# Post-attention residual, statistics and aggregation step of the VectorE program in the hand-synchronised layer kernel

A Trainium2 kernel in raw Bass for eight cores, reviewed for correctness before it was run.

## The reference

~~~python
import numpy as np
import jax
import jax.numpy as jnp
def _softmax(x, axis=-1):
    return jax.nn.softmax(x, axis=axis)
def _gelu(x):
    return jax.nn.gelu(x, approximate=True)
def _silu(x):
    return jax.nn.silu(x)
def _sigmoid(x):
    return jax.nn.sigmoid(x)
def _layernorm(x, axis=-1, eps=1e-5):
    m = jnp.mean(x, axis=axis, keepdims=True)
    v = jnp.var(x, axis=axis, keepdims=True)
    return (x - m) / jnp.sqrt(v + eps)
def _scatter_add(tgt, idx, src, axis=0):
    return tgt.at[idx].add(src)
def _segment_sum(src, seg, n):
    return jax.ops.segment_sum(src, seg, n)
kernel_name = 'mk_seq_postln_d1_jaxref_1024_7c282a'
def setup_inputs(seed: int = 0):
    np.random.seed(seed)
    _w = jnp.asarray
    def _L0_attn_setup():
        import jax, jax.numpy as jnp
        import numpy as np
        DIM = 1024
        NUM_HEADS = 16
        NUM_KV_HEADS = 2
        HEAD_DIM = DIM // NUM_HEADS
        REPEATS = NUM_HEADS // NUM_KV_HEADS
        WINDOW = 256
        HALF = WINDOW // 2
        BATCH, SEQ = (2, 2048)
        key = jax.random.key(seed)
        ks = jax.random.split(key, 9)
        sc = 1.0 / np.sqrt(DIM)
        return {'x': jax.random.normal(ks[0], (BATCH, SEQ, DIM), jnp.float32), 'Wq': jax.random.normal(ks[1], (DIM, NUM_HEADS * HEAD_DIM), jnp.float32) * sc, 'bq': jax.random.normal(ks[2], (NUM_HEADS * HEAD_DIM,), jnp.float32) * 0.01, 'Wk': jax.random.normal(ks[3], (DIM, NUM_KV_HEADS * HEAD_DIM), jnp.float32) * sc, 'bk': jax.random.normal(ks[4], (NUM_KV_HEADS * HEAD_DIM,), jnp.float32) * 0.01, 'Wv': jax.random.normal(ks[5], (DIM, NUM_KV_HEADS * HEAD_DIM), jnp.float32) * sc, 'bv': jax.random.normal(ks[6], (NUM_KV_HEADS * HEAD_DIM,), jnp.float32) * 0.01, 'Wo': jax.random.normal(ks[7], (DIM, DIM), jnp.float32) * sc, 'bo': jax.random.normal(ks[8], (DIM,), jnp.float32) * 0.01}
    _L0_attn_in = _L0_attn_setup()
    def _L0_ffn_setup():
        import jax, jax.numpy as jnp
        import numpy as np
        OUT_FEATURES = 512
        IN_FEATURES = 512
        def _unfold_tt(G1, G2):
            W = jnp.einsum('abcd,cefg->abefdg', G1, G2)
            return W.reshape(OUT_FEATURES, IN_FEATURES)
        key = jax.random.key(seed)
        ks = jax.random.split(key, 5)
        std = np.sqrt(2.0 / IN_FEATURES).astype(np.float32)
        x = jax.random.normal(ks[0], (8, 4096, 2 * IN_FEATURES), dtype=jnp.float32)
        G1_R = jax.random.uniform(ks[1], (1, 32, 4, 32), jnp.float32, -std, std)
        G2_R = jax.random.uniform(ks[2], (4, 16, 1, 16), jnp.float32, -std, std)
        G1_I = jax.random.uniform(ks[3], (1, 32, 4, 32), jnp.float32, -std, std)
        G2_I = jax.random.uniform(ks[4], (4, 16, 1, 16), jnp.float32, -std, std)
        bias_real = jnp.zeros((OUT_FEATURES,), jnp.float32)
        bias_imag = jnp.zeros((OUT_FEATURES,), jnp.float32)
        return {'x': x, 'G1_R': G1_R, 'G2_R': G2_R, 'G1_I': G1_I, 'G2_I': G2_I, 'bias_real': bias_real, 'bias_imag': bias_imag}
    _L0_ffn_in = _L0_ffn_setup()
    _d = {
        "L0_attn_x": _L0_attn_in["x"],
        "L0_attn_Wq": _L0_attn_in["Wq"],
        "L0_attn_bq": _L0_attn_in["bq"],
        "L0_attn_Wk": _L0_attn_in["Wk"],
        "L0_attn_bk": _L0_attn_in["bk"],
        "L0_attn_Wv": _L0_attn_in["Wv"],
        "L0_attn_bv": _L0_attn_in["bv"],
        "L0_attn_Wo": _L0_attn_in["Wo"],
        "L0_attn_bo": _L0_attn_in["bo"],
        "L0_ffn_G1_R": _L0_ffn_in["G1_R"],
        "L0_ffn_G2_R": _L0_ffn_in["G2_R"],
        "L0_ffn_G1_I": _L0_ffn_in["G1_I"],
        "L0_ffn_G2_I": _L0_ffn_in["G2_I"],
        "L0_ffn_bias_real": _L0_ffn_in["bias_real"],
        "L0_ffn_bias_imag": _L0_ffn_in["bias_imag"],
    }
    _x0 = _d["L0_attn_x"]
    _d["L0_attn_x"] = jax.random.normal(jax.random.fold_in(jax.random.key(seed), 1), (16, 2048, 1024), dtype=_x0.dtype)
    del _x0
    return _d
def reference(L0_attn_x, L0_attn_Wq, L0_attn_bq, L0_attn_Wk, L0_attn_bk, L0_attn_Wv, L0_attn_bv, L0_attn_Wo, L0_attn_bo, L0_ffn_G1_R, L0_ffn_G2_R, L0_ffn_G1_I, L0_ffn_G2_I, L0_ffn_bias_real, L0_ffn_bias_imag):
    def _L0_attn_ref(x, Wq, bq, Wk, bk, Wv, bv, Wo, bo):
        import jax, jax.numpy as jnp
        import numpy as np
        DIM = 1024
        NUM_HEADS = 16
        NUM_KV_HEADS = 2
        HEAD_DIM = DIM // NUM_HEADS
        REPEATS = NUM_HEADS // NUM_KV_HEADS
        WINDOW = 256
        HALF = WINDOW // 2
        BATCH, SEQ = (2, 2048)
        b, s, _ = x.shape
        q = (x @ Wq + bq).reshape(b, s, NUM_HEADS, HEAD_DIM).transpose(0, 2, 1, 3)
        k = (x @ Wk + bk).reshape(b, s, NUM_KV_HEADS, HEAD_DIM).transpose(0, 2, 1, 3)
        v = (x @ Wv + bv).reshape(b, s, NUM_KV_HEADS, HEAD_DIM).transpose(0, 2, 1, 3)
        kp = jnp.pad(k, ((0, 0), (0, 0), (HALF, HALF), (0, 0)))
        vp = jnp.pad(v, ((0, 0), (0, 0), (HALF, HALF), (0, 0)))
        idx = jnp.arange(s)[:, None] + jnp.arange(WINDOW)[None, :]
        k_win = kp[:, :, idx]
        v_win = vp[:, :, idx]
        qg = q.reshape(b, NUM_KV_HEADS, REPEATS, s, HEAD_DIM)
        scores = jnp.einsum('bgrsd,bgswd->bgrsw', qg, k_win)
        probs = jax.nn.softmax(scores, axis=-1)
        out = jnp.einsum('bgrsw,bgswd->bgrsd', probs, v_win)
        out = out.reshape(b, NUM_HEADS, s, HEAD_DIM).transpose(0, 2, 1, 3).reshape(b, s, DIM)
        return out @ Wo + bo
    def _L0_ffn_ref(x, G1_R, G2_R, G1_I, G2_I, bias_real, bias_imag):
        import jax, jax.numpy as jnp
        import numpy as np
        OUT_FEATURES = 512
        IN_FEATURES = 512
        def _unfold_tt(G1, G2):
            W = jnp.einsum('abcd,cefg->abefdg', G1, G2)
            return W.reshape(OUT_FEATURES, IN_FEATURES)
        W_real = _unfold_tt(G1_R, G2_R)
        W_imag = _unfold_tt(G1_I, G2_I)
        x_real, x_imag = jnp.split(x, 2, axis=-1)
        out_real = x_real @ W_real.T - x_imag @ W_imag.T + bias_real
        out_imag = x_real @ W_imag.T + x_imag @ W_real.T + bias_imag
        return jnp.concatenate([out_real, out_imag], axis=-1)
    x = L0_attn_x
    x = _layernorm(x + _L0_attn_ref(x, L0_attn_Wq, L0_attn_bq, L0_attn_Wk, L0_attn_bk, L0_attn_Wv, L0_attn_bv, L0_attn_Wo, L0_attn_bo), axis=-1)
    x = _layernorm(x + _L0_ffn_ref(x, L0_ffn_G1_R, L0_ffn_G2_R, L0_ffn_G1_I, L0_ffn_G2_I, L0_ffn_bias_real, L0_ffn_bias_imag), axis=-1)
    return x
~~~

## The kernel before

This version failed with a data race:

~~~text
RaceCondition: Single-core race (core 0)
READ(xr) without proper synchronization with prior op WRITE(xr) which is DVE instruction #35, but this READ is only synchronized with DVE instructions through #33.
Prior Instruction I-6895 : DVE TensorTensor out=[dt.float32@xr_set+512:[[4096, 128], [1, 512]]] in=[dt.float32@pW1_set:[[512, 128], [1, 512]], dt.float32@xr_set+512:[[4096, 128], [1, 512]]] op=AluOpType.add  update:S[dve_w]++1
Current Instruction I-6897 : DVE BNStats out=[dt.float32@st1_set+6:[[12, 128], [1, 6]]] in=[dt.float32@xr_set+512:[[4096, 128], [1, 512]]]  update:S[dve_st]++1
~~~

~~~python
import numpy as np
import ml_dtypes
import concourse.bass as bass
import concourse.mybir as mybir
from concourse.ap import AP
from concourse.bass_utils import run_bass_kernel_spmd
F32 = mybir.dt.float32
BF16 = mybir.dt.bfloat16
AF = mybir.ActivationFunctionType
ALU = mybir.AluOpType
D = 1024
NT = 32
SEQT = 16
NG = 8
EPS = 1e-5
SHIFT = -32.0
KTW = 18 * 128
VBW = 18 * 130
PAIRS = [(0, 0), (0, 1), (2, 0), (2, 1), (1, 0), (1, 1)]
EXPOS = {0: 0, 2: 2048, 1: 4096}
def build_nc():
    nc = bass.Bass("TRN2", target_bir_lowering=False)
    def dram_in(name, shape, dt=F32):
        return nc.dram_tensor(name, shape, dt, kind="ExternalInput").ap()
    x_d = dram_in("x", [NT * 128, D])
    wq_d = dram_in("wq", [D, D])
    bq_d = dram_in("bq", [128, 8])
    wk_d = dram_in("wk", [D, 128])
    bk_d = dram_in("bk", [128, 1])
    wv_d = dram_in("wv", [D, 128])
    bv_d = dram_in("bv", [128])
    wo_d = dram_in("wo", [D, D])
    bo_d = dram_in("bo", [D])
    g1_d = [dram_in("g1r", [128, 32]), dram_in("g1i", [128, 32])]
    g2_d = [dram_in("g2r", [4, 256]), dram_in("g2i", [4, 256])]
    beta_d = dram_in("beta", [D])
    ident_d = dram_in("ident", [128, 128], BF16)
    mask_d = dram_in("mask", [128, 256], BF16)
    dmask_d = dram_in("dmask", [128, 512], BF16)
    y_d = nc.dram_tensor("y", [NT * 128, D], F32, kind="ExternalOutput").ap()
    def sb(name, cols, dt):
        return nc.alloc_sbuf_tensor(name, [128, cols], dt).ap()
    wq_sb = sb("wq_sb", 8192, BF16)
    wo_sb = sb("wo_sb", 8192, BF16)
    wk_sb = sb("wk_sb", 1024, BF16)
    wv_sb = sb("wv_sb", 1024, BF16)
    wrt = sb("wrt", 2048, BF16)
    wit = sb("wit", 2048, BF16)
    witn = sb("witn", 2048, BF16)
    x_bf = sb("x_bf", 4 * D, BF16)
    XT = sb("XT", 2 * 4096, BF16)
    QT = sb("QT", 2 * 4096, BF16)
    KT = sb("KT", 2 * KTW, BF16)
    VB = sb("VB", 2 * VBW, BF16)
    EX = sb("EX", 2 * 6144, BF16)
    attn = sb("attn", 2 * D, BF16)
    attnT = sb("attnT", 2 * D, BF16)
    xr = sb("xr", 4 * D, F32)
    x1 = sb("x1", 2 * D, BF16)
    x1T = sb("x1T", 2 * D, BF16)
    xb = sb("xb", 4 * D, F32)
    Rrec = sb("Rrec", 16, F32)
    st1 = sb("st1", 12, F32)
    st2 = sb("st2", 12, F32)
    mv1 = sb("mv1", 4, F32)
    mv2 = sb("mv2", 4, F32)
    ln1 = sb("ln1", 2, F32)
    ln2 = sb("ln2", 2, F32)
    rs1 = sb("rs1", 2, F32)
    rs2 = sb("rs2", 2, F32)
    bq_sb = sb("bq_sb", 8, F32)
    bk_sb = sb("bk_sb", 1, F32)
    bv_b = sb("bv_b", 128, F32)
    bo_b = sb("bo_b", D, F32)
    beta_b = sb("beta_b", D, F32)
    shift = sb("shift", 1, F32)
    eps = sb("eps", 1, F32)
    ident = sb("ident_s", 128, BF16)
    mask = sb("mask_s", 256, BF16)
    dmask = sb("dmask_s", 512, BF16)
    g1b = sb("g1b", 64, BF16)
    g2b = sb("g2b", 512, BF16)
    gexp = sb("gexp", 8192, BF16)
    pS = nc.alloc_psum_tensor("pS", [128, 1024], F32).ap()
    pA = nc.alloc_psum_tensor("pA", [128, 1024], F32).ap()
    pT = nc.alloc_psum_tensor("pT", [128, 1024], BF16).ap()
    pW = [nc.alloc_psum_tensor(f"pW{i}", [128, 512], F32).ap() for i in range(3)]
    def ap(base, offset, dims):
        return AP(base.tensor, offset, dims)
    def sem(name):
        return nc.alloc_semaphore(name)
    d_const = sem("d_const")
    d_gates = sem("d_gates")
    d_wkv = sem("d_wkv")
    d_wq = [sem("d_wq0"), sem("d_wq1")]
    d_wo = sem("d_wo")
    d_xbf = [sem(f"d_xbf{i}") for i in range(4)]
    d_xr = [sem(f"d_xr{i}") for i in range(4)]
    d_y = [sem(f"d_y{i}") for i in range(4)]
    pe_w = sem("pe_w")
    pe_t = sem("pe_t")
    pe_s = sem("pe_s")
    pe_a = sem("pe_a")
    act_w = sem("act_w")
    act_e = sem("act_e")
    act_ln = sem("act_ln")
    act_r1 = sem("act_r1")
    act_r2 = sem("act_r2")
    dve_i = sem("dve_i")
    dve_g = sem("dve_g")
    dve_w = sem("dve_w")
    dve_t = sem("dve_t")
    dve_m = sem("dve_m")
    dve_n = sem("dve_n")
    dve_rc = sem("dve_rc")
    dve_st = sem("dve_st")
    dve_v1 = sem("dve_v1")
    dve_v2 = sem("dve_v2")
    dve_x1 = sem("dve_x1")
    dve_o = sem("dve_o")
    gp_i = sem("gp_i")
    gp_r = sem("gp_r")
    gp_b = sem("gp_b")
    wlist = [("G", n) for n in range(8)]
    wlist += [("K", 0), ("V", 0)] + [("Q", n) for n in range(8)]
    tlist = [("X", n) for n in range(8)]
    for i in range(NT + 2):
        g, j = i // 4, i % 4
        qkv = g + 1 < NG
        if qkv:
            wlist.append(("Q", (g + 1) * 8 + 2 * j))
        if 0 <= i - 2:
            tlist.append(("1", i - 2))
        if qkv:
            wlist.append(("Q", (g + 1) * 8 + 2 * j + 1))
        if 0 <= i - 1 < NT:
            tlist.append(("A", i - 1))
        if 0 <= i - 2:
            wlist += [("F", 2 * (i - 2)), ("F", 2 * (i - 2) + 1)]
        if 0 <= i - 1 < NT:
            wlist += [("O", 2 * (i - 1)), ("O", 2 * (i - 1) + 1)]
        if qkv:
            if j == 0:
                wlist.append(("K", g + 1))
            wlist.append(("V", (g + 1) * 4 + j))
        if i + 8 < NT:
            tlist.append(("X", i + 8))
    wpos = {u: n for n, u in enumerate(wlist)}
    tpos = {u: n for n, u in enumerate(tlist)}
    by_act = ("G", "Q", "K")
    wempty = []
    n_act = n_dve = 0
    for u in wlist:
        if u[0] in by_act:
            n_act += 1
            wempty.append((act_w, n_act))
        else:
            n_dve += 1
            wempty.append((dve_w, n_dve))
    def emptied(u):
        return wempty[wpos[u]]
    def vready(t):
        return emptied(("V", 0 if t < 4 else t))
    def bank(u):
        return pW[wpos[u] % 3]
    with nc.Block() as blk:
        @blk.sync
        def _(sp):
            sp.dma_start(ident, ident_d).then_inc(d_const, 16)
            sp.dma_start(mask, mask_d).then_inc(d_const, 16)
            sp.dma_start(dmask, dmask_d).then_inc(d_const, 16)
            sp.dma_start(bq_sb, bq_d).then_inc(d_const, 16)
            sp.dma_start(bk_sb, bk_d).then_inc(d_const, 16)
            sp.dma_start(bv_b, ap(bv_d, 0, [[0, 128], [1, 128]])).then_inc(d_const, 16)
            sp.dma_start(bo_b, ap(bo_d, 0, [[0, 128], [1, D]])).then_inc(d_const, 16)
            sp.dma_start(beta_b, ap(beta_d, 0, [[0, 128], [1, D]])).then_inc(d_const, 16)
            for t in range(4):
                sp.dma_start(xr[:, t * D:(t + 1) * D], x_d[t * 128:(t + 1) * 128, :]).then_inc(d_xr[t], 16)
            for r in range(NT):
                t = r + 4
                if t < NT:
                    sp.wait_ge(dve_x1, r + 1)
                    sp.dma_start(xr[:, t % 4 * D:(t % 4 + 1) * D],
                                 x_d[t * 128:(t + 1) * 128, :]).then_inc(d_xr[t % 4], 16)
                sp.wait_ge(dve_o, r + 1)
                sp.dma_start(y_d[r * 128:(r + 1) * 128, :],
                             xb[:, r % 4 * D:(r % 4 + 1) * D]).then_inc(d_y[r % 4], 16)
            for s in range(4):
                sp.wait_ge(d_y[s], NT // 4 * 16)
        @blk.gpsimd
        def _(gp):
            for m in range(2):
                gp.dma_start(g1b[:, m * 32:(m + 1) * 32], g1_d[m]).then_inc(d_gates, 16)
                gp.dma_start(g2b[:, m * 256:(m + 1) * 256],
                             ap(g2_d[m], 0, [[256, 4], [0, 32], [1, 256]])).then_inc(d_gates, 16)
            def load_x(t):
                gp.dma_start(x_bf[:, t % 4 * D:(t % 4 + 1) * D],
                             x_d[t * 128:(t + 1) * 128, :]).then_inc(d_xbf[t % 4], 16)
            for t in range(4):
                load_x(t)
            gp.dma_start(ap(wk_sb, 0, [[1024, 128], [128, 8], [1, 128]]),
                         ap(wk_d, 0, [[128, 128], [128 * 128, 8], [1, 128]])).then_inc(d_wkv, 16)
            gp.dma_start(ap(wv_sb, 0, [[1024, 128], [128, 8], [1, 128]]),
                         ap(wv_d, 0, [[128, 128], [128 * 128, 8], [1, 128]])).then_inc(d_wkv, 16)
            for h in range(2):
                for c in range(8):
                    gp.dma_start(wq_sb[:, c * 1024 + h * 512:c * 1024 + (h + 1) * 512],
                                 wq_d[c * 128:(c + 1) * 128, h * 512:(h + 1) * 512]).then_inc(d_wq[h], 16)
            gp.memset(KT[:, 0:128], 0.0)
            gp.memset(KT[:, 17 * 128:19 * 128], 0.0)
            gp.memset(KT[:, 35 * 128:36 * 128], 0.0).then_inc(gp_i, 1)
            for t in range(4, 8):
                gp.wait_ge(pe_t, tpos[("X", t - 4)] + 1)
                load_x(t)
            for c in range(8):
                gp.dma_start(wo_sb[:, c * 1024:(c + 1) * 1024], wo_d[c * 128:(c + 1) * 128, :]).then_inc(d_wo, 16)
            for t in range(8, 12):
                gp.wait_ge(pe_t, tpos[("X", t - 4)] + 1)
                load_x(t)
            gp.wait_ge(d_const, 8 * 16)
            for i in range(NT + 2):
                t = i + 11
                if 12 <= t < NT:
                    gp.wait_ge(pe_t, tpos[("X", t - 4)] + 1)
                    load_x(t)
                if i < NT:
                    gp.wait_ge(d_xr[i % 4], (i // 4 + 1) * 16)
                    gp.tensor_tensor(xr[:, i % 4 * D:(i % 4 + 1) * D], xr[:, i % 4 * D:(i % 4 + 1) * D],
                                     bo_b, ALU.add).then_inc(gp_r, 1)
                r = i - 2
                if r >= 0:
                    gp.wait_ge(dve_x1, r + 1)
                    if r >= 4:
                        gp.wait_ge(d_y[r % 4], r // 4 * 16)
                    gp.tensor_tensor(xb[:, r % 4 * D:(r % 4 + 1) * D], x1[:, r % 2 * D:(r % 2 + 1) * D],
                                     beta_b, ALU.add).then_inc(gp_b, 1)
        @blk.tensor
        def _(pe):
            def take_w(u):
                n = wpos[u]
                if n >= 3:
                    pe.wait_ge(*wempty[n - 3])
                return pW[n % 3]
            def take_t(u):
                n = tpos[u]
                if n >= 1:
                    pe.wait_ge(dve_t, n)
            def gates(n):
                m, dc = n // 4, n % 4
                if dc == 0:
                    pe.wait_ge(dve_g, m + 1)
                p = take_w(("G", n))
                for e in range(16):
                    i = pe.matmul(p[:, e * 32:(e + 1) * 32],
                                  gexp[:, e * 512 + dc * 128:e * 512 + (dc + 1) * 128],
                                  g1b[:, m * 32:(m + 1) * 32], start=True, stop=True)
                i.then_inc(pe_w, 1)
            def xt(t):
                pe.wait_ge(d_xbf[t % 4], (t // 4 + 1) * 16)
                take_t(("X", t))
                for c in range(8):
                    i = pe.transpose(pT[:, c * 128:(c + 1) * 128],
                                     x_bf[:, t % 4 * D + c * 128:t % 4 * D + (c + 1) * 128], ident)
                i.then_inc(pe_t, 1)
            def rhs_x(g, c):
                return ap(XT, g % 2 * 4096 + c * 128, [[8192, 128], [1024, 4], [1, 128]])
            def k_proj(g):
                p = take_w(("K", g))
                for c in range(8):
                    i = pe.matmul(p, wk_sb[:, c * 128:(c + 1) * 128], rhs_x(g, c), start=c == 0, stop=c == 7)
                i.then_inc(pe_w, 1)
            def v_tile(p, col, t):
                for c in range(8):
                    i = pe.matmul(p[:, col:col + 128],
                                  XT[:, t // 4 % 2 * 4096 + t % 4 * 1024 + c * 128:
                                     t // 4 % 2 * 4096 + t % 4 * 1024 + (c + 1) * 128],
                                  wv_sb[:, c * 128:(c + 1) * 128], start=c == 0, stop=c == 7)
                return i
            def q_proj(n):
                g, t = n // 8, n % 8
                p = take_w(("Q", n))
                for c in range(8):
                    i = pe.matmul(p, wq_sb[:, c * 1024 + t * 128:c * 1024 + (t + 1) * 128], rhs_x(g, c),
                                  start=c == 0, stop=c == 7)
                i.then_inc(pe_w, 1)
            def scores(s, k):
                c, pair = PAIRS[k]
                n = 6 * s + k
                if n >= 1:
                    pe.wait_ge(act_e, n)
                b, sl = s // SEQT, s % SEQT
                for gq in range(2):
                    i = pe.matmul(pS[:, gq * 512:(gq + 1) * 512],
                                  KT[64 * gq:64 * gq + 64, b * KTW + (sl + c) * 128:b * KTW + (sl + c + 1) * 128],
                                  ap(QT, 64 * gq * 8192 + s // 4 % 2 * 4096 + pair * 2048 + s % 4 * 128,
                                     [[8192, 64], [512, 4], [1, 128]]),
                                  start=True, stop=True, tile_position=(64 * gq, 0))
                i.then_inc(pe_s, 1)
            def av(p, pair):
                b, sl = p // SEQT, p % SEQT
                if pair == 0:
                    pe.wait_ge(dve_m, 2 * p + 2)
                    pe.wait_ge(act_e, 6 * p + 6)
                    pe.wait_ge(*vready(min(p + 1, b * SEQT + SEQT - 1)))
                if 2 * p + pair >= 1:
                    pe.wait_ge(dve_n, 2 * p + pair)
                for gq in range(2):
                    for c in range(3):
                        for hh in range(4):
                            e0 = p % 2 * 6144 + EXPOS[c] + pair * 1024 + gq * 512 + hh * 128
                            v0 = b * VBW + (sl + c) * 130 + gq * 65
                            i = pe.matmul(pA[:, gq * 512 + hh * 65:gq * 512 + (hh + 1) * 65],
                                          EX[:, e0:e0 + 128], VB[:, v0:v0 + 65],
                                          start=c == 0 and hh == 0, stop=c == 2 and hh == 3)
                i.then_inc(pe_a, 1)
            def attn_t(p):
                pe.wait_ge(dve_n, 2 * p + 2)
                take_t(("A", p))
                for c in range(8):
                    i = pe.transpose(pT[:, c * 128:(c + 1) * 128],
                                     attn[:, p % 2 * D + c * 128:p % 2 * D + (c + 1) * 128], ident)
                i.then_inc(pe_t, 1)
            def x1_t(r):
                pe.wait_ge(dve_x1, r + 1)
                take_t(("1", r))
                for c in range(8):
                    i = pe.transpose(pT[:, c * 128:(c + 1) * 128],
                                     x1[:, r % 2 * D + c * 128:r % 2 * D + (c + 1) * 128], ident)
                i.then_inc(pe_t, 1)
            def ffn(r, half):
                if half == 0:
                    pe.wait_ge(dve_t, tpos[("1", r)] + 1)
                    if r == 0:
                        pe.wait_ge(*emptied(("G", 7)))
                        pe.wait_ge(dve_g, 6)
                p = take_w(("F", 2 * r + half))
                for c in range(8):
                    if half == 0:
                        w = wrt if c < 4 else witn
                    else:
                        w = wit if c < 4 else wrt
                    i = pe.matmul(p, x1T[:, r % 2 * D + c * 128:r % 2 * D + (c + 1) * 128],
                                  w[:, c % 4 * 512:(c % 4 + 1) * 512], start=c == 0, stop=c == 7)
                i.then_inc(pe_w, 1)
            def wo(p, half):
                if half == 0:
                    pe.wait_ge(dve_t, tpos[("A", p)] + 1)
                    if p == 0:
                        pe.wait_ge(d_wo, 8 * 16)
                ps = take_w(("O", 2 * p + half))
                for c in range(8):
                    i = pe.matmul(ps, attnT[:, p % 2 * D + c * 128:p % 2 * D + (c + 1) * 128],
                                  wo_sb[:, c * 1024 + half * 512:c * 1024 + (half + 1) * 512],
                                  start=c == 0, stop=c == 7)
                i.then_inc(pe_w, 1)
            pe.wait_ge(d_gates, 4 * 16)
            for n in range(8):
                gates(n)
            pe.wait_ge(d_const, 8 * 16)
            for t in range(4):
                xt(t)
            pe.wait_ge(d_wkv, 2 * 16)
            pe.wait_ge(dve_t, tpos[("X", 3)] + 1)
            k_proj(0)
            p = take_w(("V", 0))
            for t in range(4):
                i = v_tile(p, t * 128, t)
            i.then_inc(pe_w, 1)
            for t in range(4, 8):
                xt(t)
            for n in range(8):
                if n % 4 == 0:
                    pe.wait_ge(d_wq[n // 4], 8 * 16)
                q_proj(n)
            pe.wait_ge(dve_i, 1)
            pe.wait_ge(gp_i, 1)
            for s in range(NT + 2):
                p, r = s - 1, s - 2
                g, j = s // 4, s % 4
                qkv = g + 1 < NG
                if s < NT:
                    if j == 0:
                        pe.wait_ge(*emptied(("Q", g * 8 + 7)))
                    if s == 0 or j == 3 and s + 1 < NT:
                        pe.wait_ge(*emptied(("K", (s + 1) // 4)))
                    scores(s, 0)
                if 0 <= p < NT:
                    av(p, 0)
                if qkv:
                    if j == 0:
                        pe.wait_ge(dve_t, tpos[("X", (g + 1) * 4 + 3)] + 1)
                    q_proj((g + 1) * 8 + 2 * j)
                if s < NT:
                    scores(s, 1)
                if 0 <= p < NT:
                    av(p, 1)
                if r >= 0:
                    x1_t(r)
                if qkv:
                    q_proj((g + 1) * 8 + 2 * j + 1)
                if s < NT:
                    scores(s, 2)
                if 0 <= p < NT:
                    attn_t(p)
                if r >= 0:
                    ffn(r, 0)
                if s < NT:
                    scores(s, 3)
                if r >= 0:
                    ffn(r, 1)
                if s < NT:
                    scores(s, 4)
                if 0 <= p < NT:
                    wo(p, 0)
                if s < NT:
                    scores(s, 5)
                if 0 <= p < NT:
                    wo(p, 1)
                if qkv:
                    if j == 0:
                        k_proj(g + 1)
                    t = (g + 1) * 4 + j
                    v_tile(take_w(("V", t)), 0, t).then_inc(pe_w, 1)
                if s + 8 < NT:
                    xt(s + 8)
        @blk.scalar
        def _(act):
            def q_out(n):
                g, t = n // 8, n % 8
                act.wait_ge(pe_w, wpos[("Q", n)] + 1)
                if t == 0 and g >= 2:
                    act.wait_ge(pe_s, 6 * 4 * (g - 1))
                act.activation(QT[:, g % 2 * 4096 + t * 512:g % 2 * 4096 + (t + 1) * 512], bank(("Q", n)),
                               AF.Identity, bias=bq_sb[:, t:t + 1]).then_inc(act_w, 1)
            def k_out(g):
                act.wait_ge(pe_w, wpos[("K", g)] + 1)
                k0 = g // 4 * KTW + (g % 4 * 4 + 1) * 128
                act.activation(KT[:, k0:k0 + 512], bank(("K", g)), AF.Identity, bias=bk_sb).then_inc(act_w, 1)
            def ex(s, k):
                c, pair = PAIRS[k]
                act.wait_ge(pe_s, 6 * s + k + 1)
                if k == 0 and s >= 2:
                    act.wait_ge(pe_a, 2 * (s - 1))
                e0 = s % 2 * 6144 + EXPOS[c] + pair * 1024
                act.activation(EX[:, e0:e0 + 1024], pS, AF.Exp, bias=shift).then_inc(act_e, 1)
            def rstd(r, done, mv, ln, rs, out, n):
                act.wait_ge(done, r + 1)
                act.activation(ln[:, r % 2:r % 2 + 1], mv[:, r % 2 * 2 + 1:r % 2 * 2 + 2], AF.Ln,
                               bias=eps).then_inc(act_ln, 1)
                act.wait_ge(act_ln, n)
                act.activation(rs[:, r % 2:r % 2 + 1], ln[:, r % 2:r % 2 + 1], AF.Exp,
                               scale=-0.5).then_inc(out, 1)
            act.wait_ge(d_const, 8 * 16)
            act.wait_ge(dve_i, 1)
            for n in range(8):
                m, dc = n // 4, n % 4
                act.wait_ge(pe_w, wpos[("G", n)] + 1)
                dst = wrt if m == 0 else wit
                act.activation(ap(dst, dc * 512, [[2048, 128], [16, 32], [1, 16]]),
                               ap(bank(("G", n)), 0, [[512, 128], [1, 32], [32, 16]]),
                               AF.Copy).then_inc(act_w, 1)
            k_out(0)
            for n in range(8):
                q_out(n)
            n_ln = 0
            for s in range(NT + 2):
                p, r = s - 1, s - 2
                g, j = s // 4, s % 4
                qkv = g + 1 < NG
                if r >= 0:
                    n_ln += 1
                    rstd(r, dve_v1, mv1, ln1, rs1, act_r1, n_ln)
                if s < NT:
                    ex(s, 0)
                if qkv:
                    q_out((g + 1) * 8 + 2 * j)
                if s < NT:
                    ex(s, 1)
                if qkv:
                    q_out((g + 1) * 8 + 2 * j + 1)
                if s < NT:
                    ex(s, 2)
                    ex(s, 3)
                    ex(s, 4)
                if r >= 0:
                    n_ln += 1
                    rstd(r, dve_v2, mv2, ln2, rs2, act_r2, n_ln)
                if s < NT:
                    ex(s, 5)
                if qkv and j == 0:
                    k_out(g + 1)
        @blk.vector
        def _(v):
            n_st = 0
            def gate_products(m):
                v.wait_ge(d_gates, 4 * 16)
                v.wait_ge(d_const, 8 * 16)
                if m == 1:
                    v.wait_ge(pe_w, wpos[("G", 3)] + 1)
                v.tensor_tensor(ap(gexp, 0, [[8192, 128], [512, 16], [16, 32], [1, 16]]),
                                ap(g2b, m * 256, [[512, 128], [16, 16], [0, 32], [1, 16]]),
                                ap(dmask, 0, [[512, 128], [0, 16], [16, 32], [1, 16]]),
                                ALU.mult).then_inc(dve_g, 1)
            def x_out(t):
                v.wait_ge(pe_t, tpos[("X", t)] + 1)
                x0 = t // 4 % 2 * 4096 + t % 4 * 1024
                v.tensor_copy(XT[:, x0:x0 + 1024], pT).then_inc(dve_t, 1)
            def v_out(t, n):
                u = ("V", t)
                v.wait_ge(pe_w, wpos[u] + 1)
                v0 = t // SEQT * VBW + (t % SEQT + 1) * 130
                p = bank(u)
                v.tensor_tensor(ap(VB, v0, [[2 * VBW, 128], [130, n], [65, 2], [1, 64]]),
                                ap(p, 0, [[512, 128], [128, n], [64, 2], [1, 64]]),
                                ap(bv_b, 0, [[128, 128], [0, n], [64, 2], [1, 64]]),
                                ALU.add).then_inc(dve_w, 1)
            def masked(s, k):
                v.wait_ge(act_e, 6 * s + 2 * k + 2)
                e = ap(EX, s % 2 * 6144 + 2048 * k, [[2 * 6144, 128], [128, 16], [1, 128]])
                v.tensor_tensor(e, e, ap(mask, k * 128, [[256, 128], [0, 16], [1, 128]]),
                                ALU.mult).then_inc(dve_m, 1)
            def norm(p, pair):
                n = 2 * p + pair + 1
                v.wait_ge(pe_a, n)
                rec = Rrec[:, pair * 8:(pair + 1) * 8]
                v.reciprocal(ap(Rrec, pair * 8, [[16, 128], [4, 2], [1, 4]]),
                             ap(pA, 64, [[1024, 128], [512, 2], [65, 4]])).then_inc(dve_rc, 1)
                v.wait_ge(dve_rc, n)
                v.tensor_tensor(ap(attn, p % 2 * D + pair * 256, [[2 * D, 128], [512, 2], [64, 4], [1, 64]]),
                                ap(pA, 0, [[1024, 128], [512, 2], [65, 4], [1, 64]]),
                                ap(Rrec, pair * 8, [[16, 128], [4, 2], [1, 4], [0, 64]]),
                                ALU.mult).then_inc(dve_n, 1)
            def t_out(u, dst, slot):
                v.wait_ge(pe_t, tpos[u] + 1)
                v.tensor_copy(dst[:, slot * D:(slot + 1) * D], pT).then_inc(dve_t, 1)
            def residual(u, buf, slot, half, ready, n):
                if half == 0:
                    v.wait_ge(ready, n)
                v.wait_ge(pe_w, wpos[u] + 1)
                b0 = slot * D + half * 512
                v.tensor_tensor(buf[:, b0:b0 + 512], bank(u), buf[:, b0:b0 + 512], ALU.add).then_inc(dve_w, 1)
            def stats(u, buf, slot, half, st):
                v.wait_ge(*emptied(u))
                b0 = slot * D + half * 512
                return v.bn_stats(st[:, half * 6:(half + 1) * 6], buf[:, b0:b0 + 512])
            def aggregate(st, mv, r, done):
                v.bn_aggr(mv[:, r % 2 * 2:r % 2 * 2 + 2], st[:, 0:12]).then_inc(done, 1)
            v.memset(shift, SHIFT)
            v.memset(eps, EPS)
            v.memset(VB, 0.0).then_inc(dve_i, 1)
            gate_products(0)
            gate_products(1)
            v.wait_ge(dve_i, 1)
            v.memset(ap(VB, 64, [[2 * VBW, 128], [65, 72]]), 1.0).then_inc(dve_i, 1)
            for dc in range(4):
                v.wait_ge(*emptied(("G", 4 + dc)))
                v.tensor_scalar(witn[:, dc * 512:(dc + 1) * 512], wit[:, dc * 512:(dc + 1) * 512],
                                -1.0, None, ALU.mult).then_inc(dve_g, 1)
            for t in range(4):
                x_out(t)
            v_out(0, 4)
            for t in range(4, 8):
                x_out(t)
            for s in range(NT + 2):
                p, r = s - 1, s - 2
                g, j = s // 4, s % 4
                if r >= 0:
                    residual(("O", 2 * r + 1), xr, r % 4, 1, None, 0)
                    stats(("O", 2 * r + 1), xr, r % 4, 1, st1).then_inc(dve_st, 1)
                    n_st += 1
                    v.wait_ge(dve_st, n_st)
                    aggregate(st1, mv1, r, dve_v1)
                if 0 <= p < NT:
                    norm(p, 0)
                if r >= 0:
                    v.wait_ge(act_r1, r + 1)
                    if r >= 2:
                        v.wait_ge(gp_b, r - 1)
                    v.tensor_scalar(x1[:, r % 2 * D:(r % 2 + 1) * D], xr[:, r % 4 * D:(r % 4 + 1) * D],
                                    mv1[:, r % 2 * 2:r % 2 * 2 + 1], rs1[:, r % 2:r % 2 + 1],
                                    ALU.subtract, ALU.mult).then_inc(dve_x1, 1)
                if s < NT:
                    masked(s, 0)
                if 0 <= p < NT:
                    norm(p, 1)
                if r >= 0:
                    t_out(("1", r), x1T, r % 2)
                if 0 <= p < NT:
                    t_out(("A", p), attnT, p % 2)
                if r >= 0:
                    residual(("F", 2 * r), xb, r % 4, 0, gp_b, r + 1)
                    stats(("F", 2 * r), xb, r % 4, 0, st2)
                if s < NT:
                    masked(s, 1)
                if r >= 0:
                    residual(("F", 2 * r + 1), xb, r % 4, 1, None, 0)
                    stats(("F", 2 * r + 1), xb, r % 4, 1, st2).then_inc(dve_st, 1)
                    n_st += 1
                    v.wait_ge(dve_st, n_st)
                    aggregate(st2, mv2, r, dve_v2)
                if 0 <= p < NT:
                    residual(("O", 2 * p), xr, p % 4, 0, gp_r, p + 1)
                    stats(("O", 2 * p), xr, p % 4, 0, st1)
                if r >= 0:
                    v.wait_ge(act_r2, r + 1)
                    v.tensor_scalar(xb[:, r % 4 * D:(r % 4 + 1) * D], xb[:, r % 4 * D:(r % 4 + 1) * D],
                                    mv2[:, r % 2 * 2:r % 2 * 2 + 1], rs2[:, r % 2:r % 2 + 1],
                                    ALU.subtract, ALU.mult).then_inc(dve_o, 1)
                if g + 1 < NG:
                    v_out((g + 1) * 4 + j, 1)
                if s + 8 < NT:
                    x_out(s + 8)
    return nc
def _consts():
    bf = ml_dtypes.bfloat16
    p = np.arange(128)
    f = np.arange(128)
    left = (p[:, None] >= f[None, :]).astype(np.float32)
    dmask = ((p[:, None] % 32) == (np.arange(512)[None, :] // 16)).astype(np.float32)
    return dict(ident=np.eye(128, dtype=np.float32).astype(bf),
                mask=np.concatenate([left, 1.0 - left], axis=1).astype(bf),
                dmask=dmask.astype(bf))
def _in_maps(L0_attn_x, L0_attn_Wq, L0_attn_bq, L0_attn_Wk, L0_attn_bk,
             L0_attn_Wv, L0_attn_bv, L0_attn_Wo, L0_attn_bo,
             L0_ffn_G1_R, L0_ffn_G2_R, L0_ffn_G1_I, L0_ffn_G2_I,
             L0_ffn_bias_real, L0_ffn_bias_imag):
    def arr(a):
        return np.asarray(a, dtype=np.float32)
    def con(a):
        return np.ascontiguousarray(a)
    x = con(arr(L0_attn_x))
    perm = np.concatenate([np.concatenate([np.arange(64 * t, 64 * t + 64),
                                           np.arange(512 + 64 * t, 512 + 64 * t + 64)])
                           for t in range(8)])
    shared = dict(
        wq=con(arr(L0_attn_Wq)[:, perm]), bq=con(arr(L0_attn_bq)[perm].reshape(8, 128).T),
        wk=con(arr(L0_attn_Wk)), bk=con(arr(L0_attn_bk).reshape(128, 1)),
        wv=con(arr(L0_attn_Wv)), bv=con(arr(L0_attn_bv)),
        wo=con(arr(L0_attn_Wo)), bo=con(arr(L0_attn_bo)),
        g1r=con(arr(L0_ffn_G1_R).reshape(32, 128).T), g1i=con(arr(L0_ffn_G1_I).reshape(32, 128).T),
        g2r=con(arr(L0_ffn_G2_R).reshape(4, 256)), g2i=con(arr(L0_ffn_G2_I).reshape(4, 256)),
        beta=con(np.concatenate([arr(L0_ffn_bias_real), arr(L0_ffn_bias_imag)])),
        **_consts())
    return [dict(x=con(x[2 * c:2 * c + 2].reshape(4096, 1024)), **shared) for c in range(8)]
def kernel(**inputs):
    nc = build_nc()
    in_maps = _in_maps(**inputs)
    res = run_bass_kernel_spmd(nc, in_maps, core_ids=list(range(8)))
    out = np.concatenate([r["y"].reshape(2, 2048, 1024) for r in res.results], axis=0)
    return out
~~~

## The change

VectorE should empty the shared `pW` banks in exactly the order in which `wlist` numbers them, so that the `dve_w` counts from `emptied(u)` name the right instruction. The second half of the output projection is therefore added into `xr`, measured and aggregated in the trip that produces it, ahead of `v_out`. It no longer waits for the start of the next trip. The first layer norm's mean and variance are then computed before VectorE begins the next trip, for ScalarE's `rstd(r, dve_v1, ...)`.

~~~diff
--- before.py
+++ after.py
@@ -563,14 +563,8 @@
                 x_out(t)
             for s in range(NT + 2):
                 p, r = s - 1, s - 2
                 g, j = s // 4, s % 4
-                if r >= 0:
-                    residual(("O", 2 * r + 1), xr, r % 4, 1, None, 0)
-                    stats(("O", 2 * r + 1), xr, r % 4, 1, st1).then_inc(dve_st, 1)
-                    n_st += 1
-                    v.wait_ge(dve_st, n_st)
-                    aggregate(st1, mv1, r, dve_v1)
                 if 0 <= p < NT:
                     norm(p, 0)
                 if r >= 0:
                     v.wait_ge(act_r1, r + 1)
@@ -605,8 +599,14 @@
                     v.wait_ge(act_r2, r + 1)
                     v.tensor_scalar(xb[:, r % 4 * D:(r % 4 + 1) * D], xb[:, r % 4 * D:(r % 4 + 1) * D],
                                     mv2[:, r % 2 * 2:r % 2 * 2 + 1], rs2[:, r % 2:r % 2 + 1],
                                     ALU.subtract, ALU.mult).then_inc(dve_o, 1)
+                if 0 <= p < NT:
+                    residual(("O", 2 * p + 1), xr, p % 4, 1, None, 0)
+                    stats(("O", 2 * p + 1), xr, p % 4, 1, st1).then_inc(dve_st, 1)
+                    n_st += 1
+                    v.wait_ge(dve_st, n_st)
+                    aggregate(st1, mv1, p, dve_v1)
                 if g + 1 < NG:
                     v_out((g + 1) * 4 + j, 1)
                 if s + 8 < NT:
                     x_out(s + 8)
~~~

## The check

The check is the build for the chip, then a run in the instruction-level simulator with its race detector on. The run must end, and the outputs must be finite and agree with the reference within bounds. The ways it can end:

A. it passes
B. a data race: two accesses to the same memory (SBUF, PSUM or DRAM) that nothing orders, a PSUM bank conflict among them
C. a semaphore race: a wait that different increments can meet, or an increment or clear that is not ordered with a wait and can change what the wait sees
D. deadlock or hang: instructions wait on each other for ever, whether the build finds the cycle, the simulator stops, or the run times out
E. NaN or inf turns up in an output or on the way
F. wrong values: finite, but they differ from the reference by more than the check allows
G. a read of memory that was never written or still holds another tile's data, or an access out of bounds
H. the build refuses the kernel: no space, an operand or instruction that the hardware rules do not allow, or a check of the builder such as low-precision accumulation
I. the chip stops the program with an error

## The review, before the run

**`dve_w` counts, the earlier fault.** `emptied(u)` numbers VectorE units in `wlist` order: V0=1, V4=2, O0=3, O1=4, V5=5, F0=6, F1=7, O2=8, O3=9, V6=10.
- The old code ran V5 before O1, so `wait_ge(dve_w, 4)` was met by V5. That matches the reported "through #33".
- VectorE now runs F(2r), F(2r+1), O(2p), O(2p+1), V in each trip, which is the list order.
- In trip 1, `stats(("O", 1))` waits for 4 and the fourth increment is O1 itself.
- Trips 28–33 have no Q, K or V, and trip 33 has only F62 and F63. The order holds there too.
- PE's `take_w` and `vready` use the same counts and are now exact.

**Deadlock from the move.** O(2p+1) now sits behind `v.wait_ge(act_r2, r + 1)`.
- ScalarE reaches the second `rstd` after `ex(s, 4)`, which needs `scores(s, 4)`. PE issues that before `wo(p, 0)`.
- `dve_v2` is raised earlier in the same VectorE trip.
- `wo(p, 1)` takes the bank of F(2r), which is already emptied. The next trip's Q units need O(2p), O(2p+1) or K, all emptied at the end of this trip. No cycle.
- ScalarE starts trip s with `rstd(r, dve_v1, ...)`, and that aggregate was issued at the end of VectorE trip s-1.

**`st1`.** Half 0 carries no increment. Half 1 raises `dve_st`, and the wait covers earlier VectorE instructions, as the race message's "through" wording implies. `n_st` counts F then O in each trip, in program order. The next write of `st1` follows `wait_ge(act_r1, r + 1)`, which follows `dve_v1` of the previous aggregate.

**`mv1`, `rs1`, `ln1`.** There are two slots. The slot of p-2 was last read by `x1` in trip s-1. `t_out(("1", r))` in that trip waits for PE, which waited for `dve_x1`. `n_ln` alternates first and second norm as issued.

**`xr`.** GpSimd adds `bo_b` after `d_xr`, and half 0 waits `gp_r` for p+1. Half 1 follows in program order. SP reloads the slot only after `dve_x1`, which follows both halves and their statistics.

**`xb`, `x1`.** `gp_b`, `dve_o` and `d_y` close the four `xb` slots. `x1` waits for `gp_b` at r-1, and the PE read is closed by `t_out`. The final `d_y` count is 8·16 per slot.

**Transposes.** `tlist` gives "1", A, X in each trip, and PE and VectorE use that order on the single `pT` bank. `attnT` slot p%2 is free because VectorE waited for `pe_w` of O(2(p-2)+1).

**EX, QT, KT, XT, VB.**
- `ex` waits for `pe_a` at 2(s-1).
- QT reuse waits for `pe_s` at 24(g-1).
- XT of group g is overwritten only after `xt(s + 8)`, behind its last projection on PE.
- Pad tiles of K and V are zero, with ones columns in VB, as the reference's padded softmax requires.

**PSUM.** 2+2+1+3 banks make eight. In `av` only the first matmul in each bank has `start`. The other head columns find clear bits and overwrite, as the Trainium skill's page "PSUM — Partial Sum Buffer" describes.

**Layouts.** `perm` puts head t and head 8+t on the two partition halves. Masks p≥f and p<f match keys s-128 to s+127. `gexp` times `g1b` gives W transposed, and `witn` carries the minus sign.

**Numerics.** The shift of -32 keeps exp finite: scores have a standard deviation near 8. Bf16 Q and K give score errors near 0.03 and output errors near 0.01. `x1` rounded to bf16 adds about 0.2 percent. A strict elementwise bound could object.

**Build.** The change only reorders instructions that already built.

**Least trusted place.** Trip 33: with no `norm`, the read of `mv1` by `x1` is ordered only through ScalarE's `act_r1`. That chain is sound if the detector follows transitive order. After it comes bf16 accuracy over a full run that the earlier version never finished.

A 81%, B 6%, C 1%, D 2%, E 1%, F 6%, G 1%, H 1%, I 1%.

Forecast: A.

## The result

The version passed the check. It also gave the right result on a Trainium2 chip.

## Why

**What the earlier run shows.** The race report decides the main point. `wlist` numbers VectorE's units V0=1, V4=2, O0=3, O1=4, V5=5. The earlier VectorE program ran O0, then V5, then O1 at the start of the next trip. The fourth increment of `dve_w` therefore came from V5.

Counting VectorE instructions from the first memset, without waits, gives 19 before the loop and 4 in trip 0. Trip 1 holds #24 to #34, with V5's add at #33 and the copy for X9 at #34. The add for O1 is then #35. The report names exactly these numbers: a write by #35, synchronised only "through #33". O1 also has list position 25, hence bank `pW1`, as the report shows.

**Why the count is now right.** After the change each trip runs F(2r), F(2r+1), O(2p), O(2p+1), V, which is the order of `wlist`. In `stats`, `v.wait_ge(*emptied(u))` now waits for the increment of the add just before it. Trips without a V or F unit drop the same unit from both sequences.

Putting the moved block after `v_out((g + 1) * 4 + j, 1)` would have been enough to break it (not run). V5 would again have supplied the fourth count.

**PE's use of the same counts.** `take_w` waits on `wempty[n - 3]`. Q18, in trip 5, has position 49 and takes the bank of O7, position 46, whose count is 19. In the earlier order V8 was the nineteenth increment and O7 came after it. Nothing PE waits for before Q18 covers O7, so PE could have overwritten an unread bank. That hazard was not run, because the detector stopped earlier. The new order removes it with the same edit.

**No cycle from the move.** In VectorE code order, `v.wait_ge(act_r2, r + 1)` stands ahead of the O(2p+1) add, as it already did before the move. What is new is that `v_out` and `x_out` of the trip stand behind that add, and PE issues `wo(p, 1)` ahead of the trip's V and X units. ScalarE raises `act_r2` after `ex(s, 4)`. PE issues `scores(s, 4)` before `wo(p, 0)`, and nothing up to there needs this trip's O(2p+1) emptied. The first norm's `rstd` in the next trip needs `dve_v1`, which is raised near the end of the present one.

**Statistics buffers.** The half-1 `bn_stats` raises `dve_st`, and `v.wait_ge(dve_st, n_st)` precedes `aggregate`. `n_st` is advanced in program order, F first and then O. The next write of `st1` comes after `v.wait_ge(act_r1, r + 1)`, which ScalarE grants only after `dve_v1`. The loop guard `0 <= p < NT` gives 32 aggregates, the same number as before. Leaving `r` in place of `p` in the moved lines under the new guard would have named the unit ("O", -1) in trip 1, which `wpos` does not hold (not run).

**Not settled.** The runs give no error figures, so the margin left by bf16 is unknown. The earlier version stopped at the race in trip 2, so the rest of the loop is vouched for only by the passing runs. No run isolates the other semaphores or buffers.

## On a chip

The chip run gave the right result, which does not by itself prove every ordering. The Trainium skill's page "VectorE: DVE Perf Modes" reports measured cases in which a VectorE result read by the next VectorE instruction with no semaphore wait was stale on trn2, so the waits on `dve_st`, `dve_rc` and `emptied(u)` should be kept for silicon as well as for the detector. This rests on that page and the code.

## The review in hindsight

The forecast was right. The step that decided it was renumbering the `dve_w` units in list order and comparing that with VectorE's program order: "VectorE now runs F(2r), F(2r+1), O(2p), O(2p+1), V in each trip, which is the list order." It also named the old fault correctly, as V5 meeting the wait meant for O1. The link to "through #33" was asserted rather than counted, but counting the instructions confirms it.

Two small slips did no harm. "O(2p+1) now sits behind `v.wait_ge(act_r2, r + 1)`" presents as new an order that the earlier program already had; what moved behind the O(2p+1) add is `v_out` and `x_out`. "`wo(p, 1)` takes the bank of F(2r)" is false in trip 1, which has no F units. There O1 is at position 25 and takes the bank of Q10, position 22, which ScalarE empties. The conclusion stands. The remark that `take_w` is now exact could have gone further, since the old order also left O7's bank open to Q18.

## What to carry to other kernels

When a semaphore's wait values are computed from a list, compare that list with the order in which the incrementing engine's program really runs, through the trips at both ends of the loop. A unit deferred past another unit that raises the same semaphore lets that unit's increment satisfy its count, even when the total is right. Follow every user of the same counts, since a wait that guards a read may also guard the reuse of a bank. After moving a step earlier, check for a cycle through the waits it brings in front of the steps it has overtaken.
